# A change to a kernel

A Trainium2 kernel in Tile. Each change is traced through the code before it is run; then its result is given, and at the end why.

## The inputs

From the reference program:

~~~python
kernel_name = 'mk_gnn_ffn_d2_gnn_r8_2027c5'
~~~

The reference program's inputs, by name, type and shape:

~~~text
x: float32 [1250, 512]
src: int32 [41250]
dst: int32 [41250]
L0_gnn_wc: float32 [512, 512]
L0_gnn_wn: float32 [512, 512]
L0_gnn_bias: float32 [512]
L0_ffn_ln_g: float32 [512]
L0_ffn_ln_b: float32 [512]
L0_ffn_Wq: float32 [512, 512]
L0_ffn_Wk: float32 [512, 512]
L0_ffn_Wv: float32 [512, 512]
L0_ffn_Wo: float32 [512, 512]
L0_ffn_qn_g: float32 [64]
L0_ffn_kn_g: float32 [64]
L0_ffn_gate_W: float32 [512, 8]
L0_ffn_gate_b: float32 [8]
L0_ffn_W1: float32 [8, 512, 256]
L0_ffn_b1: float32 [8, 256]
L0_ffn_W2: float32 [8, 256, 512]
L0_ffn_b2: float32 [8, 512]
L1_gnn_W_self: float32 [512, 512]
L1_gnn_W_neigh: float32 [512, 512]
L1_gnn_bias: float32 [512]
L1_gnn_gamma: float32 [512]
L1_gnn_beta: float32 [512]
L1_ffn_pos_w: float32 [512, 1, 3]
L1_ffn_pos_b: float32 [512]
L1_ffn_qkv_w: float32 [1536, 512]
L1_ffn_qkv_b: float32 [1536]
L1_ffn_wo_w: float32 [512, 512]
L1_ffn_wo_b: float32 [512]
~~~

## The kernel

This version passes the check below. Parts that the changes do not touch are left out, as marked.

~~~python
from contextlib import ExitStack
import concourse.bass as bass
import concourse.tile as tile
from concourse import bass_isa, mybir
from concourse._compat import with_exitstack
from concourse.bass import ds
from concourse.masks import make_identity
F32 = mybir.dt.float32
F16 = mybir.dt.float16
BF16 = mybir.dt.bfloat16
F32R = mybir.dt.float32r
U16 = mybir.dt.uint16
# ... lines 13 to 16 left out
N = 1250
P = 125
T = N // P
D = 512
K = D // 128
H = 8
DH = D // H
# ... lines 24 to 28 left out
G = NCK // GC
# ... lines 30 to 33 left out
BANK = 50
# ... lines 35 to 38 left out
LOWEST = -3.0e38
@with_exitstack
def tile_general(ctx: ExitStack, tc: tile.TileContext, a: dict, out: bass.AP):
    nc = tc.nc
    PSUM = bass.MemoryType.PSUM
# ... lines 44 to 46 left out
    work = ctx.enter_context(tc.tile_pool(name="work", bufs=2))
# ... lines 48 to 73 left out
    with (
        tc.tile_pool(name="edges", bufs=1) as ix,
        tc.tile_pool(name="onehot", bufs=4) as oh,
        tc.tile_pool(name="ps_adj", bufs=2, space=PSUM) as ps_adj,
    ):
# ... lines 79 to 113 left out
        nc.gpsimd.affine_select(
            out=causal, in_=causal, compare_op=ALU.is_ge, fill=LOWEST, base=0,
# ... lines 116 to 137 left out
        below = ix.tile([G, T], F32, name="below")
        nc.vector.tensor_scalar(live, low, d_max, None, op0=ALU.is_le)
        nc.vector.tensor_scalar(below, low, float(P), d_min, op0=ALU.add, op1=ALU.is_gt)
        nc.vector.tensor_mul(live, live, below)
        g_rest = ix.tile([G, 1], F32, name="g_rest")
        nc.vector.tensor_scalar(g_rest, g_end, -1.0, float(NCK + GC), op0=ALU.mult, op1=ALU.add)
        marks = ix.tile([G, 2, T], F32, name="marks")
        nc.vector.tensor_scalar(marks[:, 0, :], live, g_rest, None, op0=ALU.mult)
        nc.vector.tensor_scalar(marks[:, 1, :], live, g_end, None, op0=ALU.mult)
# ... lines 147 to 149 left out
        nc.vector.tensor_scalar(first, tops[0:1, 0, :], -1.0, float(NCK), op0=ALU.mult, op1=ALU.add)
# ... lines 151 to 155 left out
        for m in range(T):
# ... lines 157 to 174 left out
            for j, (t0, t1) in enumerate(CHUNKS):
                n = (t1 - t0) * P
                nc.tensor.matmul(acc[j][:, :n], zero[:, :P], zero[:, :n], start=False, stop=True)
                nc.scalar.copy(AT[:, m, span(t0, t1)], acc[j][:, :n])
# ... lines 179 to 188 left out
    def norm(dest, x):
# ... lines 190 to 194 left out
        nc.vector.tensor_scalar(rs, mv[:, 1:2], EPS, None, op0=ALU.add)
        nc.vector.reciprocal(rs, rs)
        nc.scalar.sqrt(rs, rs)
        nc.vector.tensor_scalar(dest, x, mv[:, 0:1], rs, op0=ALU.subtract, op1=ALU.mult)
# ... lines 199 to 206 left out
    with tc.tile_pool(name="g0", bufs=1) as g0:
        hT = g0.tile([128, K, N], F32, name="hT")
        nb = g0.tile([P, T, D], F32, name="nb")
        for t in range(T):
# ... lines 211 to 213 left out
            nc.scalar.copy(hT[:, :, span(t, t + 1)], transposed(h))
            ps = ps_mm()
            product(ps[:P], hT, t, w_n)
            nc.scalar.copy(nb[:, t, :], ps[:P])
        for t in range(T):
# ... lines 219 to 230 left out
            nc.vector.scalar_tensor_tensor(X[:, t, :], agg[:P], rc, u, op0=ALU.mult, op1=ALU.add)
    atf_pool.__exit__(None, None, None)
    def attention_out(o, sums, t):
        r = work.tile([P, H], F32, name="r")
        nc.vector.reciprocal(r, sums)
        o_sb = work.tile([P, H, DH], F32, tag="heads", name="o_sb")
        nc.vector.tensor_mul(o_sb, o[:P].rearrange("p (h d) -> p h d", h=H),
                             r[:, :, None].to_broadcast([P, H, DH]))
        oT = work.tile([128, K, P], F32, tag="xT4", name="oT")
        nc.scalar.copy(oT, transposed(o_sb.rearrange("p h d -> p (h d)")))
        return oT
    def weighted_values(o, h, probs, V, n_tiles, ap):
        pT = ap.tile([P, T, P], F32, name="pT")
        for t0 in range(0, n_tiles, 4):
# ... lines 245 to 248 left out
            nc.scalar.copy(pT[:, t0:t1, :], ps[:P, : (t1 - t0) * P].rearrange("p (t n) -> p t n", n=P))
        for t in range(n_tiles):
            nc.tensor.matmul(o[:P, h * DH : (h + 1) * DH], pT[:, t, :], V[:, t, h * DH : (h + 1) * DH],
                             start=(t == 0), stop=(t == n_tiles - 1))
    def attend(scores, values, finish):
        steps = [(i, h) for i in range(T) for h in range(H)]
        made = {steps[0]: scores(*steps[0])}
        for n, (i, h) in enumerate(steps):
            if n + 1 < len(steps):
                made[steps[n + 1]] = scores(*steps[n + 1])
            values(i, h, made.pop((i, h)))
# ... lines 260 to 266 left out
    with tc.tile_pool(name="qkv0", bufs=1) as qkv0:
# ... lines 268 to 270 left out
        for t in range(T):
# ... lines 272 to 277 left out
            for k in range(K):
                nc.scalar.activation(hT[:, k, :], ps[:, k, :], AF.Identity,
                                     bias=ln_b[:, k : k + 1], scale=ln_g[:, k : k + 1])
            for w, g, dest in ((w_q, qn_g, qT), (w_k, kn_g, kT)):
# ... lines 282 to 286 left out
                nc.vector.tensor_reduce(ss, sq.rearrange("p (h d) -> p h d", h=H), AX.X, ALU.add)
                nc.vector.tensor_scalar(ss, ss, 1e-12, None, op0=ALU.add)
                nc.vector.reciprocal(ss, ss)
                nc.scalar.sqrt(ss, ss)
                xn = work.tile([P, H, DH], F32, tag="heads", name="xn")
                nc.vector.tensor_mul(xn, ps[:P].rearrange("p (h d) -> p h d", h=H),
                                     ss[:, :, None].to_broadcast([P, H, DH]))
                nc.vector.tensor_scalar(dest[:, :, span(t, t + 1)], transposed(xn.rearrange("p h d -> p (h d)")),
                                        g, 1.0 if dest is qT else float(DH) ** 0.5, op0=ALU.mult, op1=ALU.mult)
            ps = ps_mm()
            product(ps[:P], hT, 0, w_v)
            nc.scalar.copy(V[:, t, :], ps[:P])
        w_o = load_w(a["Wo"], "w_o")
        experts = {0: load_expert(0), 1: load_expert(1)}
        with tc.tile_pool(name="att0", bufs=2) as at0:
            row_state = {}
            def scores0(i, h):
                if h == 0:
                    sums = work.tile([P, H], F32, name="sums")
                    row_state[i] = (ps_o(), sums)
                sums = row_state[i][1]
                j, b = h // 2, h % 2 * DH
                n = (i + 1) * P
                s = at0.tile([P, N], F32, name="s")
                for t0 in range(0, i + 1, 4):
                    t1 = min(t0 + 4, i + 1)
                    ps = ps_mm()
                    nc.tensor.matmul(ps[:P, : (t1 - t0) * P], qT[b : b + DH, j, span(i, i + 1)],
                                     kT[b : b + DH, j, span(t0, t1)], start=True, stop=True)
                    if t1 == i + 1:
                        if t1 - 1 > t0:
                            nc.scalar.copy(s[:, span(t0, i)], ps[:P, : (i - t0) * P])
                        nc.vector.tensor_add(s[:, span(i, i + 1)], ps[:P, span(i - t0, i - t0 + 1)], causal)
                    else:
                        nc.scalar.copy(s[:, span(t0, t1)], ps[:P, : (t1 - t0) * P])
                nm = at0.tile([P, 1], F32, name="nm")
                nc.vector.tensor_reduce(nm, s[:, :n], AX.X, ALU.max, negate=True)
                nc.scalar.activation(s[:, :n], s[:, :n], AF.Exp, bias=nm, accum_out=sums[:, h : h + 1])
# ... lines 325 to 327 left out
            def finish0(i):
                oT = attention_out(*row_state.pop(i), i)
# ... lines 330 to 336 left out
    with tc.tile_pool(name="moe", bufs=2) as moe:
        gate = moe.tile([P, T, E], F32, name="gate", bufs=1)
        for t in range(T):
# ... lines 340 to 345 left out
            nm = moe.tile([P, 1], F32, name="nm")
            nc.vector.tensor_reduce(nm, g, AX.X, ALU.max, negate=True)
            total = moe.tile([P, 1], F32, name="total")
            nc.scalar.activation(g, g, AF.Exp, bias=nm, accum_out=total)
            nc.vector.reciprocal(total, total)
            nc.vector.tensor_scalar(gate[:, t, :], g, total, None, op0=ALU.mult)
# ... lines 352 to 358 left out
        for e in range(E):
            if e + 2 < E:
                experts[e + 2] = load_expert(e + 2)
            elif e + 2 == E:
# ... lines 363 to 365 left out
            w1, w2 = experts.pop(e)
            hid = moe.tile([128, FF // 128, N], F32, name="hid")
            for f in range(FF // 128):
                for t0, t1 in CHUNKS:
# ... lines 370 to 375 left out
                    nc.scalar.activation(hid[:, f, span(t0, t1)], ps[:, :n], AF.Gelu_apprx_tanh,
                                         bias=b1[:, c : c + 1])
            for t in range(T):
# ... lines 379 to 382 left out
                nc.vector.scalar_tensor_tensor(X[:, t, :], ps[:P], gate[:, t, e : e + 1], X[:, t, :],
                                               op0=ALU.mult, op1=ALU.add)
    y_pool.__exit__(None, None, None)
    with tc.tile_pool(name="g1", bufs=1) as g1, tc.tile_pool(name="adj", bufs=2) as adj:
# ... lines 387 to 389 left out
        for t in range(T):
            h = work.tile([P, D], F32, name="h")
            norm(h, X[:, t, :])
            nc.scalar.copy(hT[:, :, span(t, t + 1)], transposed(h))
            ps = ps_mm()
            product(ps[:P], hT, t, w_m)
            nc.scalar.copy(nb[:, t, :], ps[:P])
        for t in range(T):
            at = adj.tile([P, N], F32, name="at")
            nc.gpsimd.tensor_copy(at, ATu[:, t, :])
            deg = work.tile([P, 1], F32, name="rc")
            nc.vector.tensor_reduce(deg, at, AX.X, ALU.add)
# ... lines 402 to 404 left out
            for t0, t1 in CHUNKS:
# ... lines 406 to 408 left out
                nc.scalar.copy(ad[:, t0:t1, :], ps[:P, : (t1 - t0) * P].rearrange("p (t n) -> p t n", n=P))
# ... lines 410 to 416 left out
            nc.vector.scalar_tensor_tensor(u, agg[:P], deg, u, op0=ALU.mult, op1=ALU.add)
# ... lines 418 to 424 left out
    with tc.tile_pool(name="qkv1", bufs=1) as qkv1:
# ... lines 426 to 428 left out
        with tc.tile_pool(name="conv", bufs=1) as conv:
# ... lines 430 to 433 left out
            for t in range(T):
# ... lines 435 to 437 left out
                nc.scalar.copy(hT[:, :, 1 + t * P : 1 + (t + 1) * P], transposed(h))
            for k in range(K):
                c = xT[:, k, :]
                nc.vector.tensor_scalar(c, hT[:, k, 1 : N + 1], pos_w[:, k, 1:2], pos_b[:, k : k + 1],
                                        op0=ALU.mult, op1=ALU.add)
                nc.vector.scalar_tensor_tensor(c, hT[:, k, 0:N], pos_w[:, k, 0:1], c, op0=ALU.mult, op1=ALU.add)
                nc.vector.scalar_tensor_tensor(c, hT[:, k, 2 : N + 2], pos_w[:, k, 2:3], c,
                                               op0=ALU.mult, op1=ALU.add)
                nc.gpsimd.tensor_add(c, c, hT[:, k, 1 : N + 1])
            for w, dest, c0, by in ((w_q, qT, 0, float(D) ** -0.5), (w_k, kT, K, 1.0)):
                for f in range(K):
                    for t0, t1 in CHUNKS:
# ... lines 450 to 454 left out
                        nc.vector.tensor_scalar(dest[:, f, span(t0, t1)], ps[:, :n], qk_b[:, c0 + f : c0 + f + 1],
                                                by, op0=ALU.add, op1=ALU.mult)
# ... lines 457 to 461 left out
        with tc.tile_pool(name="att1", bufs=2) as at1:
            row_state = {}
            def scores1(i, h):
                if h == 0:
                    sums = work.tile([P, H], F32, name="sums")
                    row_state[i] = (ps_o(), sums)
                sums = row_state[i][1]
                j, b = h // 2, h % 2 * DH
                s = at1.tile([P, N], F32, name="s1")
                for t0, t1 in CHUNKS:
                    ps = ps_mm()
                    nc.tensor.matmul(ps[:P, : (t1 - t0) * P], qT[b : b + DH, j, span(i, i + 1)],
                                     kT[b : b + DH, j, span(t0, t1)], start=True, stop=True)
                    nc.scalar.copy(s[:, span(t0, t1)], ps[:P, : (t1 - t0) * P])
                best = at1.tile([P, TOPK], F32, name="best")
                rest = at1.tile([P, N], F32, name="rest")
                nc.vector.max(out=best[:, 0:8], in_=s)
                nc.vector.match_replace(out=rest, in_to_replace=best[:, 0:8], in_values=s, imm_value=LOWEST)
                nc.vector.max(out=best[:, 8:16], in_=rest)
                nc.vector.match_replace(out=rest, in_to_replace=best[:, 8:16], in_values=rest, imm_value=LOWEST)
                nm = at1.tile([P, 1], F32, name="nm1")
                nc.vector.tensor_scalar(nm, best[:, 0:1], -1.0, None, op0=ALU.mult)
                nc.scalar.activation(s, s, AF.Exp, bias=nm)
                nc.vector.scalar_tensor_tensor(s, rest, LOWEST, s, op0=ALU.is_equal, op1=ALU.mult,
                                               accum_out=sums[:, h : h + 1])
                return s
            def values1(i, h, probs):
                weighted_values(row_state[i][0], h, probs, V, T, at1)
            def finish1(i):
                oT = attention_out(*row_state.pop(i), i)
                ps = ps_sm()
                for k in range(K):
                    nc.tensor.matmul(ps[:P], oT[:, k, :], w_o[:, k, :], start=(k == 0), stop=(k == K - 1))
                nc.vector.tensor_add(X[:, i, :], X[:, i, :], ps[:P])
                nc.sync.dma_start(out[span(i, i + 1), :], X[:, i, :])
            attend(scores1, values1, finish1)
# ... lines 498 to 504 left out
def tile_usual(ctx: ExitStack, tc: tile.TileContext, a: dict, out: bass.AP):
    nc = tc.nc
    PSUM = bass.MemoryType.PSUM
    def pool(name, bufs, side="right"):
# ... lines 509 to 517 left out
    EVEN, ODD = slice(0, DH), slice(DH, 128)
# ... lines 519 to 545 left out
    def stats(pool, x):
# ... lines 547 to 551 left out
        nc.vector.tensor_scalar(rs, mv[:, 1:2], EPS, None, op0=ALU.add)
# ... lines 553 to 555 left out
    def normed(dest, x, mv, rs):
        nc.vector.tensor_scalar(dest, x, mv[:, 0:1], rs, op0=ALU.subtract, op1=ALU.mult)
    def norm(dest, x):
        normed(dest, x, *stats(work, x))
    def split(hi, lo, ps):
        nc.scalar.copy(hi, ps)
# ... lines 562 to 604 left out
    nc.gpsimd.affine_select(
        out=causal, in_=causal, compare_op=ALU.is_ge, fill=LOWEST, base=0,
# ... lines 607 to 621 left out
    nc.vector.tensor_scalar(tile_s, src_f, -(P - 1) / 2.0, 1.0 / P, op0=ALU.add, op1=ALU.mult)
    nc.vector.tensor_scalar(tile_s, tile_s, MAGIC, MAGIC, op0=ALU.add, op1=ALU.subtract)
    for i in range(2):
        nc.vector.scalar_tensor_tensor(key[:, :, i], loc, float(T), tile_s, op0=ALU.mult, op1=ALU.add)
        nc.vector.scalar_tensor_tensor(loc_s[:, :, i], tile_s, -float(P), src_f, op0=ALU.mult, op1=ALU.add)
# ... lines 627 to 631 left out
    with (
        tc.tile_pool(name="ps_adj", bufs=4, space=PSUM) as ps_adj,
        tc.tile_pool(name="ps_g0", bufs=3, space=PSUM) as ps_g0,
    ):
# ... lines 636 to 646 left out
        def clear_banks(r):
            for b in sorted({b for q in range(ROUND) for b in touched.get(r * ROUND + q, ())} - opened):
                opened.add(b)
                banks[b] = ps_adj.tile([128, BANK * T], F32, name="bank")
                nc.scalar.copy(banks[b], zero)
        def counts(r, L, R):
            for q in range(ROUND):
                c = r * ROUND + q
                w0 = first_dst(c)
                for b in touched[c]:
                    d0, d1 = max(w0, b * BANK), min(w0 + WIN, (b + 1) * BANK)
                    nc.tensor.matmul(banks[b][:, (d0 - b * BANK) * T : (d1 - b * BANK) * T], L[:, q, :],
                                     R[:, q, (d0 - w0) * T : (d1 - w0) * T], start=False, stop=(c == final[b]),
                                     skip_group_check=True)
        def keep_counts(r):
            for b in sorted(banks):
                if final[b] < (r + 1) * ROUND:
                    got = banks.pop(b)[:P].rearrange("p (d s) -> p s d", s=T)
                    nc.scalar.copy(CT[:, :, b * BANK : (b + 1) * BANK], got)
# ... lines 666 to 668 left out
        def node_norm(t):
            mv, rs = hs[t]
            hs[t] = g0t.tile([P, D], F32, name="h0", bufs=2)
            nc.vector.tensor_scalar(hs[t], X[:, t, :], mv[:, 0:1], rs, op0=ALU.subtract, op1=ALU.mult)
        def node_turn(t):
            ps = ps_g0.tile([128, 512], F32, tag="tp", name="ps_tp0", bufs=1)
            h = hs.pop(t)
# ... lines 676 to 678 left out
            nc.scalar.copy(hTs[t], ps[:, : K * P].rearrange("p (k n) -> p k n", k=K))
# ... lines 680 to 697 left out
        final = {b: max(c for c in touched if b in touched[c]) for b in range(N // BANK)}
# ... lines 699 to 702 left out
        for r in range(rounds):
            if r + 2 < rounds:
                made[r + 2] = one_hots(r + 2)
            while late:
                late.pop(0)()
            clear_banks(r + 1)
            counts(r, *made.pop(r))
            keep_counts(r)
            while order and (order[0][0] <= r or r == rounds - 1):
                _, i, t = order.pop(0)
                steps0[i](t)
        while late:
            late.pop(0)()
# ... lines 716 to 740 left out
    stacks_pool, stacks_p = pool("stacks", 3)
# ... lines 742 to 745 left out
    def adj_turn(t):
# ... lines 747 to 749 left out
        for h in range(2):
# ... lines 751 to 753 left out
            nc.scalar.copy(ads[t][:, 5 * h : 5 * h + 5, :],
# ... lines 755 to 758 left out
    def adj_sum(t):
        nc.gpsimd.tensor_add(X[:, t, :], X[:, t, :], bias0)
        rc = cnts.pop(t)
# ... lines 762 to 764 left out
        ad = ads.pop(t)
        nc.vector.tensor_reduce(part, ad.bitcast(F32), AX.X, ALU.add)
# ... lines 767 to 769 left out
        nc.vector.scalar_tensor_tensor(X[:, t, :], agg[:P], rc, X[:, t, :], op0=ALU.mult, op1=ALU.add)
# ... lines 771 to 777 left out
    def turn0(t):
# ... lines 779 to 781 left out
        ps = transposed(hs.pop(t))
        for k in range(K):
            nc.scalar.activation(hT[:, k, :], ps[:, k, :], AF.Identity,
                                 bias=ln_b[:, k : k + 1], scale=ln_g[:, k : k + 1])
# ... lines 786 to 796 left out
    K2 = qkv0.tile([128, H, N], F32R, name="K2")
    V = qkv0.tile([P, T, D], F32, name="V")
    kn_gs = const.tile([128, 1], F32, name="kn_gs")
    nc.vector.tensor_scalar(kn_gs, kn_g, float(DH) ** 0.5, None, op0=ALU.mult)
    def project0(t, w):
# ... lines 802 to 806 left out
        nc.vector.tensor_reduce(ss, sq.rearrange("p (h d) -> p h d", h=H), AX.X, ALU.add)
        nc.vector.tensor_scalar(ss, ss, 1e-12, None, op0=ALU.add)
# ... lines 809 to 811 left out
    def scaled0(ps, ss):
        xn = work.tile([P, H, DH], F32, tag="heads", name="xn")
        nc.vector.tensor_mul(xn, ps[:P].rearrange("p (h d) -> p h d", h=H),
                             ss[:, :, None].to_broadcast([P, H, DH]))
        return xn
    def keep_q0(t, xn):
        nc.vector.tensor_scalar(qT[:, :, span(t, t + 1)], transposed(xn.rearrange("p h d -> p (h d)")),
                                qn_g, None, op0=ALU.mult)
    def keep_k0(t, xn):
        ps = transposed(xn.rearrange("p h d -> p (h d)"))
        for a_, (own, other) in enumerate(PAIRS):
            hi, lo = (K2[r, a_::2, span(t, t + 1)] for r in (own, other))
            nc.scalar.activation(hi, ps[own], AF.Copy, scale=kn_gs[own])
            nc.vector.scalar_tensor_tensor(lo, ps[own], kn_gs[own], hi.bitcast(F32),
                                           op0=ALU.mult, op1=ALU.subtract)
    steps = [(i, j) for i in (8, 9, 7, 6, 5, 4, 3, 2, 1, 0) for j in range(K)]
    stacks, score, es, pTs, outs, oTs, sums, rest = {}, {}, {}, {}, {}, {}, {}, []
    def on(n):
        return 0 <= n < len(steps)
    def halves0(n):
        if not on(n):
            return
        i, j = steps[n]
        S = stacks[n] = stacks_p.tile([128, 2, 2, P], F32R, name="stacks")
        for a_, (own, other) in enumerate(PAIRS):
            hi, lo = S[own, 0, a_, :], S[own, 1, a_, :]
            q = qT[own, j, span(i, i + 1)]
            nc.scalar.copy(hi, q)
            nc.gpsimd.tensor_sub(lo, q, hi.bitcast(F32))
            nc.sync.dma_start(S[other, 1, a_, :].bitcast(F32), hi.bitcast(F32))
            nc.sync.dma_start(S[other, 0, a_, :].bitcast(F32), lo.bitcast(F32))
    for t in range(T):
# ... lines 844 to 848 left out
        nc.scalar.copy(V[:, t, :], ps[:P])
# ... lines 850 to 857 left out
        hTs.pop(t)
    nc.vector.tensor_reduce(edges, deg, AX.X, ALU.add)
# ... lines 860 to 864 left out
    with (
        tc.tile_pool(name="att0", bufs=2, side="right", reuse_waits="tile") as at0,
        tc.tile_pool(name="ps_s0", bufs=1, space=PSUM, reuse_waits="tile") as ps_s0,
        tc.tile_pool(name="ps_t0", bufs=1, space=PSUM, reuse_waits="tile") as ps_t0,
        tc.tile_pool(name="ps_o0", bufs=1, space=PSUM, reuse_waits="tile") as ps_o0,
    ):
        def scores0(n, a_):
            if not on(n):
                return
            i, j = steps[n]
            ps = score[n, a_] = ps_s0.tile([P, 3 * 512], F32, tag=f"S{a_}", name="S")
            end = (i + 1) * P
            for n0 in range(0, end, 512):
                n1 = min(n0 + 512, end)
                for x in range(2):
                    w = n0 + (n1 - n0 + 1) // 2 * 2
                    nc.tensor.matmul(ps[:, n0:w], stacks[n][:, x, a_, :], K2[:, 2 * j + a_, n0:w],
                                     start=(x == 0), stop=(x == 1))
                    d0 = max(n0, i * P)
                    if x == 0 and d0 < n1:
                        nc.tensor.matmul(ps[:, d0:n1], ident_b[:P, :P], causal[:, d0 - i * P : n1 - i * P],
                                         start=False, stop=False, skip_group_check=True)
        def largest0(n, a_):
            if not on(n):
                return
            s = score[n, a_][:, : (steps[n][0] + 1) * P]
            nm = at0.tile([P, 1], F32, tag=f"nm{a_}", name="nm")
            nc.vector.tensor_reduce(nm, s, AX.X, ALU.max, negate=True)
            score[n, a_] = (s, nm)
        def weights0(n, a_):
            if not on(n):
                return
            if a_ == 0:
                sums[n] = at0.tile([P, 2], F32, name="sums0")
            s, nm = score.pop((n, a_))
            e = es[n, a_] = at0.tile([P, N], F32, tag=f"e{a_}", name="e")
            nc.scalar.activation(e[:, : (steps[n][0] + 1) * P], s, AF.Exp, bias=nm, accum_out=sums[n][:, a_ : a_ + 1])
        def sums_over0(n):
            if not on(n):
                return
            nc.vector.reciprocal(sums[n], sums[n])
            rb = at0.tile([P, 2, DH], F32, name="rb0")
            nc.gpsimd.tensor_copy(rb, sums[n][:, :, None].to_broadcast([P, 2, DH]))
            sums[n] = rb.rearrange("p h d -> p (h d)")
        def turns0(n):
            if not on(n):
                return []
            i, j = steps[n]
            pT = pTs[n] = at0.tile([P, 2, T, P], F32, name="pT")
            def turn(m, a_, t0, t1):
                ps = ps_t0.tile([128, 512], F32, tag="t", name="ps_t0")
                for t in range(t0, t1):
                    nc.tensor.transpose(ps[:P, span(t - t0, t - t0 + 1)], es[n, a_][:, span(t, t + 1)], ident[:P, :P])
# ... lines 918 to 920 left out
                else:
                    nc.scalar.copy(dest, got)
            blocks = [(a_, t0) for a_ in range(2) for t0 in range(0, i + 1, 4)]
            return [lambda m=m, a_=a_, t0=t0: turn(m, a_, t0, min(t0 + 4, i + 1)) for m, (a_, t0) in enumerate(blocks)]
        def values0(n, part):
            if not on(n):
                return
            i, j = steps[n]
            if part == 0:
                outs[n] = ps_o0.tile([128, 512], F32, tag="o", name="O")
                nc.tensor.transpose(outs[n][:, 256 : 256 + P], sums.pop(n), ident[:P, :P])
            for t in range((i + 1) * part // 3, (i + 1) * (part + 1) // 3):
                for a_ in range(2):
                    h = 2 * j + a_
                    nc.tensor.matmul(outs[n][a_ * DH : (a_ + 1) * DH, :P], V[:, t, h * DH : (h + 1) * DH],
                                     pTs[n][:, a_, t, :], start=(t == 0), stop=(t == i))
        def scale0(n):
            if not on(n):
                return
            i, j = steps[n]
            if j == 0:
                oTs[i] = at0.tile([128, K, P], F32, name="oT0")
            R = at0.tile([128, P], F32, name="R0")
            nc.scalar.copy(R, outs[n][:, 256 : 256 + P])
            nc.vector.tensor_mul(oTs[i][:, j, :], outs.pop(n)[:, :P], R)
            if j == K - 1:
                rest.extend((i, f) for f in range(K))
        def project0():
            if rest:
                i, f = rest.pop(0)
                ps = ps_o0.tile([128, 512], F32, tag="o", name="O")
                for k in range(K):
                    nc.tensor.matmul(ps[:, :P], w_o[:, k, f * 128 : (f + 1) * 128], oTs[i][:, k, :],
                                     start=(k == 0), stop=(k == K - 1))
                quarter[0] = (i, f, ps)
        def finish0():
            if quarter[0] is not None:
# ... lines 958 to 962 left out
        for a_ in range(2):
            scores0(0, a_)
        for n in range(len(steps) + 2):
            finish0()
            turns = turns0(n - 1)
            def turn(last=False):
                for f in turns if last else turns[:1]:
                    f()
                del turns[: len(turns) if last else 1]
# ... lines 972 to 991 left out
            turn(last=True)
# ... lines 993 to 996 left out
        while rest or quarter[0]:
# ... lines 998 to 1003 left out
    with tc.tile_pool(name="moe", bufs=2) as moe:
        gate = moe.tile([P, T, E], F32, name="gate", bufs=1)
        for t in range(T):
# ... lines 1007 to 1012 left out
            nm = moe.tile([P, 1], F32, name="nm")
            nc.vector.tensor_reduce(nm, g, AX.X, ALU.max, negate=True)
            total = moe.tile([P, 1], F32, name="total")
            nc.scalar.activation(g, g, AF.Exp, bias=nm, accum_out=total)
            nc.vector.reciprocal(total, total)
            nc.vector.tensor_scalar(gate[:, t, :], g, total, None, op0=ALU.mult)
# ... lines 1019 to 1025 left out
        for e in range(E):
            if e + 2 < E:
                experts[e + 2] = load_expert(e + 2)
            elif e + 2 == E:
# ... lines 1030 to 1032 left out
            w1, w2 = experts.pop(e)
            hid = moe.tile([128, FF // 128, N], F32, name="hid")
            for f in range(FF // 128):
                for t0, t1 in CHUNKS:
# ... lines 1037 to 1042 left out
                    nc.scalar.activation(hid[:, f, span(t0, t1)], ps[:, :n], AF.Gelu_apprx_tanh,
                                         bias=b1[:, c : c + 1])
            for t in range(T):
# ... lines 1046 to 1049 left out
                nc.vector.scalar_tensor_tensor(X[:, t, :], ps[:P], gate[:, t, e : e + 1], X[:, t, :],
                                               op0=ALU.mult, op1=ALU.add)
# ... lines 1052 to 1068 left out
    for t in range(T):
# ... lines 1070 to 1073 left out
        nc.scalar.copy(xT, transposed(h))
# ... lines 1075 to 1086 left out
    def cast1(t):
        if t < T:
            ads[t] = adj.tile([P, T, P], F32R, name="ad1")
            nc.scalar.copy(ads[t], CT[:, :, span(t, t + 1)])
    def adj_sum1(t):
        agg = ps_o()
        summed(agg[:P], ads.pop(t))
        u = work.tile([P, D], F32, name="u")
        nc.vector.scalar_tensor_tensor(u, agg[:P], deg[:, t : t + 1], slot[:P, t, :], op0=ALU.mult, op1=ALU.add)
        mv, rs = stats(work, u)
        us[t] = (u, mv, rs)
    def scale1_(t):
        if not 0 <= t < T:
            return
        u, mv, rs = us.pop(t)
        nm = work.tile([P, 1], F32, name="nm1_")
        nc.vector.scalar_tensor_tensor(nm, mv[:, 0:1], -1.0, rs, op0=ALU.mult, op1=ALU.mult)
        nc.scalar.activation(u, u, AF.Identity, bias=nm, scale=rs)
# ... lines 1105 to 1114 left out
    def turn1_(t):
# ... lines 1116 to 1118 left out
        nc.scalar.copy(hT[:, t, :, 1 : P + 1], transposed(hs.pop(t)))
# ... lines 1120 to 1126 left out
    def conv1(t0, t1):
        for k in range(K):
            c = xT[:, k, span(t0, t1)].rearrange("p (t n) -> p t n", n=P)
            at = hT[:, t0:t1, k, :]
            nc.scalar.activation(c, at[:, :, 1 : P + 1], AF.Identity, bias=pos_b[:, k : k + 1], scale=pos_m[:, k : k + 1])
            nc.vector.scalar_tensor_tensor(c, at[:, :, :P], pos_w[:, k, 0:1], c, op0=ALU.mult, op1=ALU.add)
            nc.vector.scalar_tensor_tensor(c, at[:, :, 2:], pos_w[:, k, 2:3], c, op0=ALU.mult, op1=ALU.add)
    pos_m = const.tile([128, K], F32, name="pos_m")
    nc.vector.tensor_scalar(pos_m, pos_w[:, :, 1], 1.0, None, op0=ALU.add)
    cast1(0)
    for t in range(T + 3):
        cast1(t + 1)
        if t < T:
            adj_sum1(t)
        stats1(t - 2)
        scale1_(t)
        normed1(t - 2)
        turn1_(t - 3)
        if t - 3 == 2:
            conv1(0, 2)
    close(work_pool, adj_pool, g1_pool, atu_pool)
    qkv1_pool, qkv1 = pool("qkv1", 1, "left")
    qT = qkv1.tile([128, K, N], F32, name="qT1")
    K2 = qkv1.tile([128, H, N], F32R, name="K2")
    V = qkv1.tile([P, T, D], F32, name="V1")
    def project1_(t0, t1):
        n = (t1 - t0) * P
        for w in (w_q, w_k):
            for f in range(K):
                ps = ps_mm()
                for k in range(K):
                    nc.tensor.matmul(ps[:, :n], w[:, k, f * 128 : (f + 1) * 128], xT[:, k, span(t0, t1)],
                                     start=(k == 0), stop=(k == K - 1))
                if w is w_q:
                    nc.vector.tensor_scalar(qT[:, f, span(t0, t1)], ps[:, :n], qk_b[:, f : f + 1],
                                            float(D) ** -0.5, op0=ALU.add, op1=ALU.mult)
                    continue
                for i, (own, other) in enumerate(PAIRS):
                    hi, lo = (K2[r, 2 * f + i, span(t0, t1)] for r in (own, other))
                    b = qk_b[own, K + f : K + f + 1]
                    nc.scalar.activation(hi, ps[own, :n], AF.Identity, bias=b)
                    nc.vector.scalar_tensor_tensor(lo, ps[own, :n], b, hi.bitcast(F32),
                                                   op0=ALU.add, op1=ALU.subtract)
    def values1_(t0, t1):
        for t in range(t0, t1):
            ps = ps_mm()
            product(ps[:P], xT, t, w_v)
            nc.vector.tensor_add(V[:, t, :], ps[:P], v_b)
    conv1(2, 6)
    project1_(0, 2)
    values1_(0, 2)
    conv1(6, 10)
    project1_(2, 6)
    values1_(2, 6)
    project1_(6, 10)
    values1_(6, 10)
    manual.__exit__(None, None, None)
    close(xc_pool, slots_pool, rows1_pool, wpool_pool, rows_pool)
    psum_pool.__exit__(None, None, None)
    TINY = 2.0 ** -22
    wo_pool, wo_p = pool("wo", 1)
    w_o = wo_p.tile([128, K, D], F32, name="w_o1")
    nc.sync.dma_start(w_o, a["wo"].rearrange("(k p) f -> p k f", p=128))
    GROUPS = ((0, 4), (4, 8), (8, 12), (12, 16), (16, 20))
    bad = const.tile([1, 1], I32, name="bad")
    with (
        tc.tile_pool(name="att1", bufs=2, side="right", reuse_waits="tile") as at1,
        tc.tile_pool(name="ps_s1", bufs=1, space=PSUM) as ps_s1,
        tc.tile_pool(name="ps_t1", bufs=1, space=PSUM) as ps_t1,
        tc.tile_pool(name="ps_o1", bufs=1, space=PSUM) as ps_o1,
    ):
# ... lines 1198 to 1207 stand in the diff
            if a_ == 0:
                stacks[i] = at1.tile([128, 2, H, P], F32R, name="stacks")
            S = stacks[i]
            own, other = PAIRS[a_]
            hi, lo = S[own, 0, a_::2, :], S[own, 1, a_::2, :]
            q = qT[own, :, span(i, i + 1)]
            nc.scalar.copy(hi, q)
# ... lines 1215 to 1268 stand in the diff
        def turn1(n, g):
            if not 0 <= n <= last:
                return
            if g == 0:
                pTs[n] = at1.tile([P, 2 * T, P], F32, name="pT1")
            turned[n, g] = ps_t1.tile([128, 512], F32, tag="t", name="ps_t1")
            g0, g1 = GROUPS[g]
            for b in range(g0, g1):
                nc.tensor.transpose(turned[n, g][:P, span(b - g0, b - g0 + 1)],
                                    es[n, b // T][:, span(b % T, b % T + 1)], ident[:P, :P])
        def keep1(n, g):
            if not 0 <= n <= last:
                return
            g0, g1 = GROUPS[g]
            nc.scalar.activation(pTs[n][:, g0:g1, :],
                                 turned.pop((n, g))[:P, : (g1 - g0) * P].rearrange("p (t n) -> p t n", n=P),
                                 AF.Relu)
        def sums1(i):
            d = sums[i] = at1.tile([P, H, TOPK], F32, name="d_best", bufs=1)
            best = bests.pop(i)
            nc.gpsimd.tensor_sub(d, best, best[:, :, 0:1].to_broadcast([P, H, TOPK]))
        def sums_exp1(i):
            nc.scalar.activation(sums[i], sums[i], AF.Exp)
        def sums_over1(i):
# ... lines 1293 to 1298 stand in the diff
        def sums_turn1(i):
            turned[i] = ps_t1.tile([128, 512], F32, tag="t", name="ps_t1")
            rb = sums.pop(i)
            for k in range(K):
                nc.tensor.transpose(turned[i][:, span(k, k + 1)], rb[:, k * 128 : (k + 1) * 128], ident[:P, :P])
        def sums_keep1(i):
            R = sums[i] = at1.tile([128, K, P], F32, name="R1", bufs=1)
            nc.scalar.copy(R, turned.pop(i)[:, : K * P].rearrange("p (k n) -> p k n", k=K))
        def scale1(i):
            nc.gpsimd.tensor_mul(oTs[i], oTs[i], sums.pop(i))
        def values1(n, t0, t1):
# ... lines 1310 to 1320 stand in the diff
            if not 0 <= n <= last:
# ... lines 1322 to 1331 stand in the diff
            projected.append((i, cols, y))
        def finish1():
            while projected:
                i, cols, y = projected.pop(0)
                if cols.start == 0:
                    ys[i] = at1.tile([P, D], F32, name="y1")
                nc.vector.tensor_add(ys[i][:, cols], X[:, i, cols], y)
                if cols.stop == D:
                    nc.sync.dma_start(out[span(i, i + 1), :], ys.pop(i))
        stacks, sums, oTs, ys, projected = {}, {}, {}, {}, []
# ... lines 1342 to 1391 stand in the diff
        nc.vector.tensor_reduce(worst[:, 0:1], signs, AX.X, ALU.add)
        nc.vector.tensor_copy(worst[:, 1:2], edges)
        nc.gpsimd.partition_all_reduce(worst, worst, P, bass_isa.ReduceOp.add)
        missing = at1.tile([1, 1], F32, name="missing", bufs=1)
        nc.vector.tensor_scalar(missing, worst[0:1, 1:2], -1.0, float(NE), op0=ALU.mult, op1=ALU.add)
        nc.vector.tensor_tensor(missing, missing, worst[0:1, 0:1], ALU.max)
        nc.vector.tensor_scalar(bad, missing, 0.5, None, op0=ALU.is_gt)
    anew = nc.values_load(bad[0:1, 0:1], min_val=0, max_val=1)
    close(wo_pool, qkv1_pool, keep_pool, const_pool)
    return anew
def kernel(**inputs):
    import numpy as np
    import concourse.bacc as bacc
    from concourse.bass_utils import run_bass_kernel_spmd
    v = {k: np.asarray(x) for k, x in inputs.items()}
    def columns(x):
        return x.reshape(-1, 128).T
    src, dst = v["src"], v["dst"]
    arrays = {
        "x": v["x"],
        "src_c": src.reshape(NCK, P).T,
        "dst_c": dst.reshape(NCK, P).T,
        "dst_g": dst.reshape(G, GC * P),
        "wc": v["L0_gnn_wc"],
        "wn": v["L0_gnn_wn"],
        "bias0": v["L0_gnn_bias"],
        "ln_g": columns(v["L0_ffn_ln_g"]),
        "ln_b": columns(v["L0_ffn_ln_b"]),
        "Wq": v["L0_ffn_Wq"],
        "Wk": v["L0_ffn_Wk"],
        "Wv": v["L0_ffn_Wv"],
        "Wo": v["L0_ffn_Wo"],
        "qn_g": np.tile(v["L0_ffn_qn_g"], 2).reshape(128, 1),
        "kn_g": np.tile(v["L0_ffn_kn_g"], 2).reshape(128, 1),
        "gate_W": v["L0_ffn_gate_W"].reshape(K, 128, E).transpose(1, 0, 2),
        "gate_b": v["L0_ffn_gate_b"],
        "W1": v["L0_ffn_W1"],
        "b1": columns(v["L0_ffn_b1"]),
        "W2": v["L0_ffn_W2"],
        "b2": v["L0_ffn_b2"],
        "W_self": v["L1_gnn_W_self"].T,
        "W_neigh": v["L1_gnn_W_neigh"].T,
        "bias1": v["L1_gnn_bias"],
        "gamma": v["L1_gnn_gamma"],
        "beta": v["L1_gnn_beta"],
        "pos_w": v["L1_ffn_pos_w"].reshape(K, 128, 3).transpose(1, 0, 2),
        "pos_b": columns(v["L1_ffn_pos_b"]),
        "qkv": v["L1_ffn_qkv_w"].T,
        "qk_b": columns(v["L1_ffn_qkv_b"][: 2 * D]),
        "v_b": v["L1_ffn_qkv_b"][2 * D :],
        "wo": v["L1_ffn_wo_w"].T,
        "wo_b": v["L1_ffn_wo_b"],
    }
    nc = bacc.Bacc("TRN2", target_bir_lowering=False, num_devices=1)
    feed, args = {}, {}
    for name, x in arrays.items():
        x = np.ascontiguousarray(x)
        feed[f"in_{name}"] = x
        args[name] = nc.dram_tensor(f"in_{name}", x.shape, mybir.dt.from_np(x.dtype), kind="ExternalInput").ap()
    out = nc.dram_tensor("out", (N, D), F32, kind="ExternalOutput").ap()
# ... lines 1452 to 1455 left out
~~~

## The check

Each version is built for the chip and then run in the instruction-level simulator with its race detector on. The run must end, and the outputs must be finite and agree with the reference within bounds. A version can fail by a data race, a semaphore race, a deadlock, NaN or inf, wrong values, a read of memory that it has not written, or a refusal by the build. The simulator fills memory that was never written with NaN and refuses most reads of bytes that still belong to an earlier tile. Tile gives a tile its slot at its first write; tiles of one tag take their slots in the order in which the code first writes them, while other ready work may be reordered; a deadlock over slots is found when the kernel is built.

## Change 1, to the kernel above

~~~diff
--- before.py
+++ after.py
@@ -1198,10 +1198,7 @@
         signs = at1.tile([P, T * H], F32, name="signs", bufs=1)
         steps = [(i, j) for i in range(T) for j in range(K)]
         last = len(steps) - 1
-        S2 = ps_s1.tile([P, 6 * 512], F32, name="S2")
-        O = ps_o1.tile([128, 512], F32, name="O")
-        CUTS = ((0, 512, 1024, N), (0, 512, 1024, N))
-        found, bests, es, pTs, turned = {}, {}, {}, {}, {}
+        score, found, bests, es, pTs, outs, turned = {}, {}, {}, {}, {}, {}, {}
         def halves1(i, a_):
             if i >= T:
                 return
@@ -1215,54 +1212,60 @@
             nc.gpsimd.tensor_sub(lo, q, hi.bitcast(F32))
             nc.sync.dma_start(S[other, 1, a_::2, :].bitcast(F32), hi.bitcast(F32))
             nc.sync.dma_start(S[other, 0, a_::2, :].bitcast(F32), lo.bitcast(F32))
-        def score(a_, n0=0, n1=N):
-            return S2[:, a_ * 1536 + n0 : a_ * 1536 + n1]
-        def scores1(n, a_):
+        def scores1(n, a_, *chunks):
             if n > last:
                 return
             i, j = steps[n]
             h = 2 * j + a_
-            for n0, n1 in zip(CUTS[a_][:-1], CUTS[a_][1:]):
+            if (n, a_) not in score:
+                score[n, a_] = ps_s1.tile([P, 3 * 512], F32, tag=f"S{a_}", name="S")
+            for c in chunks:
+                n0, n1 = c * 512, min(c * 512 + 512, N)
                 for x in range(2):
-                    nc.tensor.matmul(score(a_, n0, n1), stacks[i][:, x, h, :], K2[:, h, n0:n1],
+                    nc.tensor.matmul(score[n, a_][:, n0:n1], stacks[i][:, x, h, :], K2[:, h, n0:n1],
                                      start=(x == 0), stop=(x == 1))
-        def search1(n, a_, *between):
+        def first1(n, a_):
             if n > last:
-                for f in between:
-                    f()
                 return
             i, j = steps[n]
             h = 2 * j + a_
             if h == 0:
                 bests[i] = at1.tile([P, H, TOPK], F32, name="best")
-            s = score(a_)
             top = bests[i][:, h, :]
-            rest = at1.tile([P, N], F32, name="rest", bufs=1)
             nm = at1.tile([P, 1], F32, tag=f"nm{a_}", name="nm1")
             gap = at1.tile([P, 1], F32, tag=f"gap{a_}", name="gap")
-            below = at1.tile([P, 1], F32, tag=f"below{a_}", name="below")
-            nc.vector.max(out=top[:, 0:8], in_=s)
+            nc.vector.max(out=top[:, 0:8], in_=score[n, a_][:, :N])
             nc.gpsimd.tensor_scalar(nm, top[:, 0:1], -1.0, None, op0=ALU.mult)
             nc.gpsimd.tensor_scalar(gap, top[:, 7:8], -1.0, top[:, 0:1], op0=ALU.mult, op1=ALU.max)
             nc.gpsimd.tensor_scalar(gap, gap, TINY, None, op0=ALU.mult)
-            nc.vector.match_replace(out=rest, in_to_replace=top[:, 0:8], in_values=s, imm_value=LOWEST)
-            for f in between:
-                f()
+            found[n, a_] = (nm, gap, top)
+        def without1(n, a_):
+            if n > last:
+                return
+            nm, gap, top = found[n, a_]
+            rest = at1.tile([P, N], F32, name="rest", bufs=1)
+            nc.vector.match_replace(out=rest, in_to_replace=top[:, 0:8], in_values=score[n, a_][:, :N],
+                                    imm_value=LOWEST)
+            found[n, a_] = (nm, gap, top, rest)
+        def second1(n, a_):
+            if n > last:
+                return
+            nm, gap, top, rest = found[n, a_]
+            below = at1.tile([P, 1], F32, tag=f"below{a_}", name="below")
             nc.vector.max(out=top[:, 8:16], in_=rest)
-            nc.vector.tensor_scalar(below, top[:, 15:16], -1.0, gap, op0=ALU.mult, op1=ALU.add)
-            found[n, a_] = (nm, below)
+            nc.gpsimd.tensor_scalar(below, top[:, 15:16], -1.0, gap, op0=ALU.mult, op1=ALU.add)
+            found[n, a_] = below
         def weights1(n, a_):
             if n > last:
                 return
             e = at1.tile([P, N], F32, tag=f"e{a_}", name="e")
-            nc.scalar.activation(e, score(a_), AF.Exp, bias=found[n, a_][0])
+            nc.scalar.activation(e, score[n, a_][:, :N], AF.Exp, bias=found[n, a_][0])
             es[n, a_] = e
         def select1(n, a_):
             if not 0 <= n <= last:
                 return
-            below = found.pop((n, a_))[1]
             sg = at1.tile([P, N], F16, tag=f"sg{a_}", name="sg", bufs=1)
-            nc.scalar.activation(sg, score(a_), AF.Sign, bias=below,
+            nc.scalar.activation(sg, score.pop((n, a_))[:, :N], AF.Sign, bias=found.pop((n, a_)),
                                  accum_out=signs[:, 2 * n + a_ : 2 * n + a_ + 1])
             e = es[n, a_]
             nc.gpsimd.tensor_mul(e, e, sg)
@@ -1293,6 +1296,9 @@
             r = at1.tile([P, H], F32, name="r1", bufs=1)
             nc.vector.tensor_reduce(r, sums[i], AX.X, ALU.add)
             nc.vector.reciprocal(r, r)
+            sums[i] = r
+        def sums_wide1(i):
+            r = sums[i]
             rb = at1.tile([P, H, DH], F32, name="rb1", bufs=1)
             nc.gpsimd.tensor_copy(rb, r[:, :, None].to_broadcast([P, H, DH]))
             sums[i] = rb.rearrange("p h d -> p (h d)")
@@ -1310,11 +1316,13 @@
             if not 0 <= n <= last:
                 return
             i, j = steps[n]
+            if t0 == 0:
+                outs[n] = ps_o1.tile([128, 512], F32, tag="o", name="O")
             pT = pTs[n]
             for t in range(t0, t1):
                 for a_ in range(2):
                     h = 2 * j + a_
-                    nc.tensor.matmul(O[a_ * DH : (a_ + 1) * DH, :P],
+                    nc.tensor.matmul(outs[n][a_ * DH : (a_ + 1) * DH, :P],
                                      V[:, t, h * DH : (h + 1) * DH], pT[:, a_ * T + t, :],
                                      start=(t == 0), stop=(t == T - 1))
         def outputs1(n):
@@ -1322,10 +1330,10 @@
                 return
             i, j = steps[n]
             if j == 0:
-                oTs[i] = at1.tile([128, K, P], F32, name="oT1")
-            nc.scalar.copy(oTs[i][:, j, :], O[:, :P])
-        def project1(i, c, width=D // K, y=None):
-            y = O[:P, 256 : 256 + width] if y is None else y
+                oTs[i] = at1.tile([128, K, P], F32, name="oT1", bufs=3)
+            nc.scalar.copy(oTs[i][:, j, :], outs.pop(n)[:, :P])
+        def project1(i, c, width=D // K):
+            y = ps_o1.tile([128, 512], F32, tag="o", name="O")[:P, :width]
             cols = slice(c * width, (c + 1) * width)
             for k in range(K):
                 nc.tensor.matmul(y, oTs[i][:, k, :], w_o[:, k, cols], start=(k == 0), stop=(k == K - 1))
@@ -1342,50 +1350,62 @@
         with tc.manual_schedule():
             for a_ in range(2):
                 halves1(0, a_)
-            scores1(0, 0)
+            scores1(0, 0, 2, 0, 1)
             for n in range(len(steps) + 3):
-                i, c = (n - K) // K, n % K
-                ended = 0 <= i < T
+                i, c = n // K - 1, n % K
+                i = i if i < T else None
+                final = i == T - 1
+                if i is not None and i >= 0 and c == 1 and not final:
+                    sums_over1(i)
+                first1(n, 0)
+                values1(n - 2, 0, 5)
                 select1(n - 1, 1)
-                search1(n, 0, finish1)
-                if ended and c == 0:
-                    sums1(i)
                 turn1(n - 1, 0)
+                values1(n - 2, 5, 8)
                 keep1(n - 1, 0)
+                without1(n, 0)
+                scores1(n, 1, 2, 1, 0)
+                if n <= last and c < 2:
+                    halves1(steps[n][0] + 1, c)
+                weights1(n, 0)
                 turn1(n - 1, 1)
-                values1(n - 2, 0, T // 2)
-                weights1(n, 0)
+                values1(n - 2, 8, T)
                 keep1(n - 1, 1)
-                scores1(n, 1)
-                values1(n - 2, T // 2, T)
-                if ended and c == 0:
+                second1(n, 0)
+                outputs1(n - 2)
+                if i is not None and i >= 0:
+                    if c == 0:
+                        sums1(i)
+                    if c == 1 and not final:
+                        sums_wide1(i)
+                    if c == (1 if final else 2):
+                        sums_turn1(i)
+                        sums_keep1(i)
+                    if c == (1 if final else 3):
+                        scale1(i)
+                first1(n, 1)
+                select1(n, 0)
+                turn1(n - 1, 2)
+                if i is not None and i >= 1:
+                    project1(i - 1, c)
+                if final and c == 2:
+                    project1(i, 0, D)
+                scores1(n + 1, 0, 2)
+                keep1(n - 1, 2)
+                if i is not None and i >= 0 and c == 0:
                     sums_exp1(i)
-                    sums_over1(i)
-                outputs1(n - 2)
-                select1(n, 0)
-                search1(n, 1)
-                if ended and c == 1:
-                    sums_turn1(i)
-                    sums_keep1(i)
-                    scale1(i)
-                turn1(n - 1, 2)
-                keep1(n - 1, 2)
+                    if final:
+                        sums_over1(i)
+                        sums_wide1(i)
+                without1(n, 1)
                 turn1(n - 1, 3)
-                if c >= 2 and ended:
-                    if i < T - 1:
-                        project1(i, c - 2)
-                    elif c == 2:
-                        project1(i, 0, D, ps_t1.tile([128, 512], F32, tag="t", name="ps_t1")[:P])
-                elif c < 2 and 0 <= i - 1:
-                    project1(i - 1, c + 2)
-                scores1(n + 1, 0)
+                keep1(n - 1, 3)
+                scores1(n + 1, 0, 0, 1)
                 weights1(n, 1)
-                keep1(n - 1, 3)
                 turn1(n - 1, 4)
                 keep1(n - 1, 4)
-                if n <= last and steps[n][1] >= 2:
-                    halves1(steps[n][0] + 1, steps[n][1] - 2)
-            finish1()
+                second1(n, 1)
+                finish1()
         nc.vector.tensor_scalar(signs, signs, float(N - 2 * TOPK), None, op0=ALU.add)
         nc.vector.tensor_mul(signs, signs, signs)
         worst = at1.tile([P, 2], F32, name="worst", bufs=1)
~~~

### Trace

1. The hunks, in order.
- H1: the single tiles `S2` (6 banks) and `O` (1 bank) go; dicts `score`, `outs` come.
- H2: `scores1` allocates `ps_s1` tiles [P,1536], tags `S0`/`S1`, filled by chunk; `search1` splits into `first1`, `without1`, `second1`; `found` changes content per stage; `below` moves to GpSimd; `select1` pops `score` and `found`.
- H3: `sums_over1` splits off `sums_wide1` (`r1`, `rb1`, bufs=1).
- H4: `outs[n]` from `ps_o1`, tag `o`.
- H5: `oT1` gets bufs=3; `project1` takes `y` from tag `o`.
- H6: the loop inside `manual_schedule` is reordered.

2. PSUM. `S0` and `S1` are 1536 fp32 = 3 banks each, `t` 1, `o` 1: 8 of 8. Chunks: c=0 is 0:512, c=1 is 512:1024, c=2 is 1024:1250 (226 columns, even). Each starts on a bank edge with `start=(x == 0)`, so no group clears another's bits. The final `project1(9, 0, 512)` writes [125,512] fp32, exactly one bank.

3. Is `found` the right shape at each reader? Head 0 of trip n: `first1` gives a 3-tuple, `without1` a 4-tuple, `weights1(n, 0)` takes `[0]` = `nm`, `second1` stores `below`, `select1(n, 0)` pops it. Head 1: `first1`, `without1`, `weights1(n, 1)`, `second1(n, 1)`, then `select1(n - 1, 1)` next trip. Both `weights1` calls precede their `second1`, so `[0]` is `nm` each time.

4. Score slots, bufs=1. `S0`: the prologue writes chunks 2,0,1. In trip n the readers are `first1`, `without1`, `weights1`, `select1(n, 0)`; only afterwards `scores1(n + 1, 0, 2)` allocates the next tile, and chunks 0,1 follow before `first1(n+1, 0)`. `S1`: `select1(n - 1, 1)` comes before `scores1(n, 1, 2, 1, 0)`, which precedes `first1(n, 1)`. At n=39 `scores1(40, ...)` returns; `select1(39, 1)` runs at n=40. All 1250 columns are written before each read, and each old tile's readers precede the new first write.

5. Tag `o`, one slot. Per trip: `values1(n - 2, 0, 5)` allocates; t runs 0–4, 5–7, 8–9 with start at 0, stop at 9; heads write partitions 0–63 and 64–127, separate quadrants. `outputs1` reads and pops. Then `project1` allocates `y`, read by `finish1()` at the trip's end. Could one trip hold two unread `y` tiles? `project1(i - 1, c)` and the final `project1(i, 0, D)` both fire at n=42 if i=9, c=2.

6. Running that: loop is n=0..42 (40+3). n=40: i=9, c=0; n=41: c=1; n=42: i=9, c=2; `final` is true for all three. `i = i if i < T` never gives None, as 42//4−1 = 9. At n=42, `i >= 1` calls `project1(8, 2)`: tile y_a of tag `o`, written by 4 matmuls. Next line `final and c == 2` calls `project1(9, 0, 512)`: tile y_b, same tag, pool `ps_o1` bufs=1.

7. Who releases y_a? Its only reader is `nc.vector.tensor_add(ys[i][:, cols], X[:, i, cols], y)` in `finish1()`, emitted later in the code than y_b's matmuls. The data dependence is not cyclic across engines: the add on DVE needs y_a's matmuls and `ys[8]`, first written at n=40. Between the y_b matmuls and `finish1` at n=42 every call has an index above `last`=39 (`keep1(41, …)`, `turn1(41, …)`, `without1(42, 1)`, `second1(42, 1)`) and returns. So DVE's next instruction is the y_a add, and it waits for nothing behind y_b on TensorE. Whether `manual_schedule` lets a slot be granted to a write that the code places before the previous owner's reader, this trace leaves open. If slots are assigned walking in code order, y_b finds none and the build reports a deadlock; if the per-engine order alone is fixed, it resolves.

8. Coverage of the projections. Tile i−1 is projected for c=0..3 in the trips of i. Tile 7: n=36..39, four quarters, DMA at `cols.stop == D`. Tile 8: needs i=9, c=0..3, that is n=40..43. The loop ends at n=42. So `project1(8, 3)` never runs: columns 384:512 of `ys[8]` are not written, `cols.stop == D` is never met for i=8, and `dma_start(out[span(8, 9), :], …)` is never issued. In the old code tile 8 took c−2 at n=38,39 and c+2 at n=40,41, so 43 trips sufficed; the new lag of one tile needs 44. Rows 1000–1124 of `out` get no write from this function.

9. Does another writer cover them? `tile_general` writes all of `out`, and `anew` comes from `bad`, set when `missing > 0.5`; the lines using `anew` are left out. `signs` is filled for all 80 columns by `select1`, with the same quantities as before, so this change gives `bad` no cause to rise. Unwritten memory holds NaN in the simulator, so 125 output rows stay NaN.

10. `y1` slots (bufs=2). `ys[8]` allocated at n=40, never read; `ys[7]` was sent at n=39, so `ys[9]` at n=42 has the other slot. `ys[8]` is only left in the dict.

11. Sums chain. `bests[i]` is complete at `second1(4i+3, 1)`, the trip before c=0. Non-final: c=0 `sums1`, `sums_exp1`; c=1 `sums_over1`, `sums_wide1`; c=2 turn, keep; c=3 `scale1`. `oTs[i]` is finished by `outputs1(4i+3)` at n=4i+5 (c=1), before c=3. Final: n=40 sums through wide; n=41 `outputs1(39)`, then turn, keep, scale. `bests[i+1]` is allocated before `sums1(i)`: two live, bufs=2. `sums_turn1` sits between `keep1(…,1)` and `turn1(…,2)`, when `t` is free; keys i and (n,g) differ.

12. `oT1`: tile i lives from n=4i+2 to its last projection at 4i+11; tile i+2 starts at 4i+10, tile i+3 at 4i+14. Three slots hold that. The extra slot is 2000 bytes per partition; the SBUF total cannot be formed.

13. Other lifetimes. `turn1(n-1, 0..1)` read blocks 0–7 (head 0, selected last trip); group 2 reads blocks 8–11, with head 1 selected earlier in the trip. `e0`: n−1 and n live, bufs=2. `pT1`: n−1 written while n−2 is read, two. `stacks[i+1]` is written at j=0,1, read from n=4i+3, with `stacks[i-1]` done. `below` on GpSimd uses SBUF operands only, an immediate and the pointer `gap`, the mix of the neighbouring `gap` line; `gap` was written on the same partitions earlier.

14. Weighing. Two faults, both at the tail. The double `o` allocation at n=42 would be met first, at build, but step 7 shows no cycle over engine queues, and it is a deadlock only under a strict code-order slot walk. The missing `project1(8, 3)` is certain on every schedule: tile 8 is never stored. The forecast is NaN in rows 1000–1124 of the output, with a build-time deadlock a close second.

Verdict before the run: it produces NaN or inf (chance of passing: 3 in 100).

### Result

The version produced NaN or inf.

~~~text
output 0 (1250, 512): relative error nan (under 2e-2 is asked for); farthest at (1000, 0): nan for 269.1142272949219; 64000 of 640000 elements are not finite
~~~

## Trying a fix

Step 8 found this fault. The 64000 non-finite elements are 125 rows of 512 from row 1000, exactly tile 8, whose last quarter `project1(8, 3)` needs n=43. A repair must supply that trip; extending the range keeps the new one-tile lag intact.

~~~diff
--- before.py
+++ after.py
@@ -1352,5 +1352,5 @@
                 halves1(0, a_)
             scores1(0, 0, 2, 0, 1)
-            for n in range(len(steps) + 3):
+            for n in range(len(steps) + 4):
                 i, c = n // K - 1, n % K
                 i = i if i < T else None
~~~

At n=43, i=9 and c=3, so `project1(8, 3)` runs and `finish1` adds columns 384:512 and stores `ys[8]`. Every other staged call returns on its index guard. `ys[8]` and `ys[9]` fill the two `y1` slots, and three `oT1` slots suffice. The two `o` tiles of n=42 already got through the build, since the failing version reached the output comparison. The remaining risk is a value error that the NaN hid. Chance of passing: 93 in 100.

The patched version passed the check.

The run confirms that a trip at n=43 cures the fault: tile 8 is finished and stored, and all values agree (not run on a chip). No part of the change is given up. The price is one further pass through the loop, in which only `project1(8, 3)` and `finish1` do work. The two `o` tiles of trip 42 remain and pass again. The try's "A repair must supply that trip" is too strict: `oTs[8]` is complete by then, so calling `project1(8, 3)` in trip 42 is another possible place, untested.

## Why change 1 failed

A pipelined loop with no code after it to serve what is left has to run until every stage has served every item, and here the item left unserved was tile 8, while the last one, tile 9, was served by its own call in trip 42; the rule follows from `range` and from the `cols.stop == D` guard in `finish1`. In the kernel before the change, `project1(i, c - 2)` and `project1(i - 1, c + 2)` finished tile 8 in trips 38 to 41, inside the same bound.

A chip would be harmed too: by the code, `tile_usual` never writes those rows, so they keep whatever `out` held (not run).

The trace in hindsight. Step 8 decided it by counting trips for tile 8 against the loop bound.

Step 14's "Two faults, both at the tail" is false: there was one. The failing version was built and ran to the end, so the two `o` tiles allocated in trip 42 gave no deadlock. The patched version keeps that double allocation and passes, which settles the doubt of step 7 for this code.

Step 9 rested on left-out lines, the use of `anew`; the NaN rows show that no other writer covered them. Step 12 left the SBUF total unformed; the build found room.

To carry over. When a software-pipelined loop is rescheduled so that a stage lags further, list for the last tiles, as many as the lag or a special case at the end can touch, every trip that the stage needs and compare with the loop bound. Confirm that the condition guarding the store, here `cols.stop == D`, is met once for every tile.
